# A change to a kernel

A Trainium2 kernel in raw Bass. Each change is traced through the code before it is run; then its result is given, and at the end why.

## The inputs

From the reference program:

~~~python
kernel_name = 'mk_adaln_d2_jaxref_r8_3ee3b4'
~~~

The reference program's inputs, by name, type and shape:

~~~text
L0_attn_x: float32 [1, 2048, 256]
L0_attn_Wq: float32 [256, 256]
L0_attn_bq: float32 [256]
L0_attn_Wk: float32 [256, 256]
L0_attn_bk: float32 [256]
L0_attn_Wv: float32 [256, 256]
L0_attn_bv: float32 [256]
L0_ffn_router_w: float32 [8, 256]
L0_ffn_gate_w: float32 [8, 256, 176]
L0_ffn_up_w: float32 [8, 256, 176]
L0_ffn_down_w: float32 [8, 176, 256]
L0_ffn_s_gate_w: float32 [256, 352]
L0_ffn_s_gate_b: float32 [352]
L0_ffn_s_up_w: float32 [256, 352]
L0_ffn_s_up_b: float32 [352]
L0_ffn_s_down_w: float32 [352, 256]
L0_ffn_s_down_b: float32 [256]
L0_c: float32 [1, 256]
L0_wmod: float32 [256, 1536]
L1_attn_A_l: float32 [32, 32]
L1_attn_r_l: float32 [1]
L1_attn_B_l: float32 [32, 32]
L1_attn_C_l: float32 [32, 32]
L1_ffn_weight: float32 [256, 256]
L1_ffn_bias: float32 [256]
L1_c: float32 [1, 256]
L1_wmod: float32 [256, 1536]
~~~

## The kernel

This version passes the check below. Parts that the changes do not touch are left out, as marked.

~~~python
import struct
from contextlib import ExitStack
import concourse.bass as bass
import numpy as np
from concourse import mybir
F32 = mybir.dt.float32
BF16 = mybir.dt.bfloat16
F32R = mybir.dt.float32r
ALU = mybir.AluOpType
ACT = mybir.ActivationFunctionType
AX = mybir.AxisListType
P = 128
T, D = 2048, 256
KT = D // P
NT = T // P
CH = 512
NC = T // CH
TPC = CH // P
H, DH = 16, 16
G = 4
NG = H // G
NU = NC * NG
MT = T // P
BLK = 6
KR = BLK * DH
NM = 3
Q_PART = (0, 0, 1, 0, 2, 1)
K_PART = (0, 1, 0, 2, 0, 1)
VW = 32
E, I, SI = 8, 176, 352
IE = E * I // P
IA = E * I + SI
NI = -(-IA // P)
LAST = IA - (NI - 1) * P
DX = 32
CR = 32
EARLY = 4
UP_PIECES = (0, EARLY, 9)
EPS = 1e-5
LEAD = 5
PROJECTIONS = [("k", 0), ("k", 1), ("q", 0), ("k", 2), ("k", 3), ("q", 1), ("q", 2), ("q", 3)]
ITEMS = [(which, c, ft) for which, c in PROJECTIONS for ft in range(KT)]
EASY = 10
FILL = [("v", 0), ("v", 1), ("i", 10), ("i", 11)] + [("v", i) for i in range(2, 8)] + [("i", n) for n in range(12, 16)]
AHEAD = 2
TURN_MAX = MT + 1 - LEAD
MI = G * TPC
def build(nc, x_in, wq, bq, wk, bk, wv, bv, routerT, gate_w, up_w, down_w, sg_w, sg_b, su_w, su_b,
          sd_w, sd_b, c0, wmod0, AT, r_l, BT, CT, w1, b1, c1, wmod1, out):
    ctx = ExitStack()
    base = -(-nc.sbuf_base // 64) * 64
    top = [base]
    def region(nbytes):
        at = top[0]
        top[0] += -(-nbytes // 32) * 32
        assert top[0] <= nc.sbuf_usable_end, top[0]
        return at
    def at(name, shape, dt, offset):
        return nc.alloc_sbuf_tensor_at(name, shape, dt, offset=offset)
    def new(name, shape, dt=F32):
        n = int(np.prod(shape[1:])) * (2 if dt == BF16 else 4)
        return at(name, shape, dt, region(n))
    with ctx:
        x = new("x", [P, NT, D])
        hT_reg = region(KT * T * 4)
        ident = new("ident", [P, P])
        wv_reg = region((KT + 1) * D * 4)
        wv_sb = at("wv_sb", [P, KT, D], F32, wv_reg)
        bv_row = at("bv_row", [P, D], F32, wv_reg + KT * D * 4)
        sel = at("sel", [3 * CR, E * I], BF16, wv_reg)
        rows0 = new("rows0", [P, 4, D])
        GCA, GSA, GA, GB = range(4)
        mcol = [new(f"mcol{n}", [P, 12]) for n in range(2)]
        mv0, rs0 = new("mv0", [P, NT, 2]), new("rs0", [P, NT])
        mv1, rs1 = new("mv1", [P, TPC, 2]), new("rs1", [P, TPC])
        bn_st = new("bn_st", [P, TPC, 6])
        veps = new("veps", [P, TPC])
        m05 = new("m05", [P, TPC])
        ones = new("ones", [P, P])
        c_col = [new(f"c_col{n}", [P, KT]) for n in range(2)]
        c_sil = [new(f"c_sil{n}", [P, KT]) for n in range(2)]
        bq_col, bk_col = new("bq_col", [P, KT]), new("bk_col", [P, KT])
        mxp = new("mxp", [P, MI, 2])
        nmx = new("nmx", [P, MI])
        nm32, nmr = new("nm32", [MI, P]), new("nmr", [MI, P])
        nmp = new("nmp", [MI, NM, P], BF16)
        rec = new("rec", [P, TPC, G])
        rw = new("rw", [P, KT, E])
        rw_hi, rw_lo = new("rw_hi", [P, KT, E], F32R), new("rw_lo", [P, KT, E], F32R)
        bg, bu = new("bg", [P, NI]), new("bu", [P, NI])
        AT_sb, BT_sb, CT_sb = new("AT_sb", [DX, DX]), new("BT_sb", [DX, DX]), new("CT_sb", [DX, DX])
        r_col = new("r_col", [P, 1])
        wq_sb = new("wq_sb", [P, KT, D])
        k_reg = region(H * T * 2)
# ... lines 95 to 98 left out
        v_reg = region(MT * H * VW * 4)
        hT = at("hT", [P, KT, T], F32, hT_reg)
        kst = at("kst", [P, H, T], BF16, k_reg)
# ... lines 102 to 110 left out
        att_u = at("att_u", [P, TPC, G, DH], F32, e_reg + 4096)
        xt = at("xt", [P, D], F32, e_reg + 5120)
        vp = at("vp", [P, MT, H, VW], F32, v_reg)
# ... lines 114 to 118 left out
        SPARE = H * T * 2 // 4
# ... lines 120 to 166 left out
        ps = ctx.enter_context(nc.psum_tensor("ps", [P, 8, CH], F32))
# ... lines 168 to 182 left out
        v_ps, v_s, vb_s, vconst = sem("v_ps"), sem("v_s"), sem("vb_s"), sem("vconst")
# ... lines 184 to 187 left out
        nmT_ps, nmT_s, nm_step, nm_s = sem("nmT_ps"), sem("nmT_s"), sem("nm_step"), sem("nm_s")
# ... lines 189 to 230 left out
        def pair(ap):
            return ap.unsqueeze(1).to_broadcast([P, 2, D])
# ... lines 233 to 235 left out
        def _(sp):
# ... lines 237 to 241 left out
            sp.dma_start(bv_row[:], bv.unsqueeze(0).to_broadcast([P, D])).then_inc(wv_in, 16)
# ... lines 243 to 250 left out
            def load_k(g, sem_):
                for b in range(BLK):
                    sp.dma_start(kst[DH * b:DH * (b + 1), G * g:G * (g + 1), :],
                                 kd[K_PART[b]].rearrange("(h d) n -> d h n", d=DH)[:, G * g:G * (g + 1), :]
                                 ).then_inc(sem_, 16)
            def load_q(g, c):
                for b in range(BLK):
                    sp.dma_start(qst[DH * b:DH * (b + 1), g, :, :],
                                 qd[Q_PART[b]].rearrange("(h d) n -> d h n", d=DH)[:, G * g:G * (g + 1), bass.ts(c, CH)]
# ... lines 260 to 269 left out
            def store_items(lo, hi):
                for n in range(lo, hi):
                    which, c, ft = ITEMS[n]
                    sp.wait_ge(split_s, n + 1)
                    if which == "k":
# ... lines 275 to 290 left out
            sp.wait_ge(nm_s, 1)
            store_max(0)
            sp.wait_ge(nm_in, 16 * NM)
            for v in range(2, G):
                load_q(v, 0)
                sp.wait_ge(q_in, 16 * BLK * (v + 1))
                sp.wait_ge(nm_s, v)
                store_max(v - 1)
                sp.wait_ge(nm_in, 16 * NM * v)
            for v in range(G, NU):
# ... lines 301 to 304 left out
                sp.wait_ge(nm_s, v)
# ... lines 306 to 309 left out
            sp.wait_ge(nm_s, NU)
# ... lines 311 to 322 left out
            sp.dma_start(sdb_row[:], sd_b.unsqueeze(0).to_broadcast([P, D])).then_inc(l1_in, 16)
            sp.dma_start(b1_row[:], b1.unsqueeze(0).to_broadcast([P, D])).then_inc(l1_in, 16)
# ... lines 325 to 333 left out
        def _(pe):
            def mod_columns(n, wmod_n, bank, cols):
                for j in cols:
                    for k in range(KT):
                        last = nc.tensor.matmul(ps[:, bank, j:j + 1], wmod_n[:, k, P * j:P * (j + 1)],
                                                c_sil[n][:, k:k + 1], start=k == 0, stop=k == KT - 1)
                last.then_inc(mcol_ps, 1)
            def mod_row(wmod_n, cb_n, j, bank):
                for k in range(KT):
                    last = nc.tensor.matmul(ps[:, bank, :], cb_n[:, k, :], wmod_n[:, k, CH * j:CH * (j + 1)],
# ... lines 344 to 354 left out
            def project(n, parts=range(2)):
                which, c, ft = ITEMS[n]
                w = wk_sb if which == "k" else wq_sb
# ... lines 358 to 366 left out
            def project_v(i, parts=range(2)):
                if i >= 2 and 0 in parts:
                    pe.wait_ge(v_s, i - 1)
# ... lines 370 to 376 left out
            def fill(i, parts=range(2)):
                which, n = FILL[i]
                if which == "v":
                    project_v(n, parts)
                else:
                    project(n, parts)
# ... lines 383 to 407 left out
            for i in range(AHEAD):
                fill(i)
# ... lines 410 to 418 left out
            def max_row(v, bank):
                pe.wait_ge(nmx_s, v + 1)
                nc.tensor.transpose(ps[0:MI, bank, 0:P], nmx[:], ident[:]).then_inc(nmT_ps, 1)
            def unit(u, g, ahead, first=False, extra={}, banks=(4, 5, 6)):
                pe.wait_ge(nm_in, (u + 1) * (16 * NM))
                for t in range(MT):
                    run = (t + LEAD < MI and ahead >= 1) or (t + LEAD >= MI and ahead >= 2)
                    nxt = t + LEAD < MI
                    i = (t + LEAD) % MI
                    v, vg = (u + 1, (g + 1) % NG) if nxt else (u + 2, (g + 2) % NG)
                    if run and i == 0:
                        pe.wait_ge(q_in, (u + 3) * (16 * BLK))
                    pairs = v * (2 * MI) + 2 * i
                    late = t == 4 and not first
                    place = (2, 3) if late else (1, 1) if t == TURN_MAX and ahead >= 1 else (1, 2)
                    for k in range(G):
                        n = G * t + k
                        turn_max = k == 1 and t == TURN_MAX and ahead >= 1
                        if turn_max:
                            pe.wait_ge(p_s, u * (G * MT) + n - len(banks) + 1)
                            max_row(u + 1, banks[n % len(banks)])
                        for p in range(2):
                            if run and place[p] == k:
                                if late and p == 0:
                                    pe.wait_ge(oT_s, u)
                                maxima(vg, i, p, pairs + p)
                        if turn_max:
                            pe.wait_ge(nmT_s, u + 2)
                        if n >= len(banks):
                            pe.wait_ge(p_s, u * (G * MT) + n - len(banks) + 1)
                        elif n == 0 and not first:
                            pe.wait_ge(p_s, u * (G * MT))
                        nc.tensor.matmul(ps[:, banks[n % len(banks)], :], kst[0:KR + NM, G * g + k, P * t:P * (t + 1)],
                                         qst[0:KR + NM, g, k, :], start=True, stop=True).then_inc(sc_ps, 1)
                    if t == 0 and not first:
                        weigh((g - 1) % NG, MT - 1)
                    if t >= 1:
                        if t == 1 and not first:
                            pe.wait_ge(o_s, u)
                        weigh(g, t - 1)
                    if t == 3 and not first:
                        pe.wait_ge(o_s, u)
                        if ahead >= 1:
                            pe.wait_ge(mx_read, pairs + 1)
                        for j in range(TPC):
                            last = nc.tensor.transpose(ps[:, 0, P * j:P * (j + 1)], o_sb[:, P * j:P * (j + 1)], ident[:])
                        last.then_inc(oT_ps, 1)
                    for work in extra.get(t, ()):
                        work()
            def weigh(g, t):
                for k in range(G):
# ... lines 470 to 483 stand in the diff
            pe.wait_ge(q_in, 16 * BLK * 2)
            for i in range(LEAD):
                for p in range(2):
# ... lines 487 to 492 stand in the diff
            pe.wait_ge(q32_s, len(ITEMS))
            pe.wait_ge(kst_in[2], 32 * BLK)
            unit(0, 0, 2, first=True)
            with pe.Fori(0, NC - 1) as c:
                for g in range(1, NG + 1):
                    unit(c * NG + g, g % NG, 2)
            def turn(q, ft, bank):
                pe.wait_ge(xh_s, TPC * (q + 1))
                for j in range(TPC):
                    last = nc.tensor.transpose(ps[:, bank, P * j:P * (j + 1)], xh1[:, j, P * ft:P * (ft + 1)], ident[:])
                last.then_inc(tr_ps, 1)
            def turn1(c, ft):
                def work():
                    if c or ft:
                        pe.wait_ge(h_full_s, KT * c + ft)
                    turn(ln(1, c), ft, 1)
                return work
            def hT_pair(part, k, c):
                return (hT_hi[:, k, bass.ts(c, CH)], hT_lo[:, bass.ds((c * KT + k) * CH, CH)])[part]
            def logits(c, bank, col):
                pe.wait_ge(h_lo_s, KT * (c + 1))
                pe.wait_ge(rw_s, 2)
                for j in range(TPC):
                    n = 0
                    for k in range(KT):
                        lo_at = (c * KT + k) * CH + P * j
                        for a, b in ((hT_hi[:, k, CH * c + P * j:CH * c + P * (j + 1)], rw_hi),
                                     (hT_hi[:, k, CH * c + P * j:CH * c + P * (j + 1)], rw_lo),
                                     (hT_lo[:, lo_at:lo_at + P], rw_hi)):
                            last = nc.tensor.matmul(ps[:, bank, col + E * j:col + E * (j + 1)], a, b[:, k, :],
                                                    start=n == 0, stop=n == 3 * KT - 1)
                            n += 1
                last.then_inc(lg_ps, 1)
            def turn_combine(c, bank):
                pe.wait_ge(ce_s, c + 1)
                for j in range(TPC):
                    last = nc.tensor.matmul(ps[0:3 * CR, bank, P * j:P * (j + 1)],
                                            ce3[:, j, :, :].rearrange("p a e -> p (a e)"), ident_bf[:], start=True, stop=True)
                last.then_inc(ce_ps, 1)
            def combine_in_bank0(c):
                pe.wait_ge(oT_s, NU - 1)
                if c:
                    pe.wait_ge(ceT_s, c)
# ... lines 536 to 543 left out
            def down(n, it, c_read):
# ... lines 545 to 547 left out
                for part, (a, b) in enumerate(((hid_hi, wd_hi), (hid_hi, wd_lo), (hid_lo, wd_hi))):
# ... lines 549 to 651 left out
            def l1_uw(c):
                pe.wait_ge(ux_s, 1)
                pe.wait_ge(hc_s, 2)
                for n, w in enumerate((BT_sb, CT_sb)):
# ... lines 656 to 735 left out
                for h in range(2):
                    end_turn(m, h)
                for h in range(2):
                    end_product(m, h, w, done)
        @block.scalar
        def _(act):
            act.dma_start(c_col[0][:], c0.rearrange("o (k p) -> p (o k)", p=P), allow_slow_non_contiguous=True).then_inc(c0_in, 16)
            wmod_v = wmod0.rearrange("(k p) n -> p k n", p=P)
            for j in range(3):
                cols = slice(CH * j, CH * (j + 1))
                act.dma_start(wmod_sb[:, :, cols], wmod_v[:, :, cols]).then_inc(mod_in if j else mod_a, 16)
            act.wait_ge(c0_in, 16)
            nc.scalar.activation(c_sil[0][:], c_col[0][:], ACT.Silu).then_inc(c_ready, 1)
            small = [(bk_col[:], bk.rearrange("(k p) -> p k", p=P)), (bq_col[:], bq.rearrange("(k p) -> p k", p=P)),
                     (c_col[1][:], c1.rearrange("o (k p) -> p (o k)", p=P)),
                     (rw[:], routerT.rearrange("(k p) e -> p k e", p=P)),
                     (AT_sb[:], AT), (BT_sb[:], BT), (CT_sb[:], CT), (r_col[:], r_l.unsqueeze(0).to_broadcast([P, 1]))]
            for dst, src in small:
                act.dma_start(dst, src, allow_slow_non_contiguous=True).then_inc(small_in, 16)
            act.wait_ge(bias0, 1)
            n_small = len(small)
            for b_sb, b in ((bg, sg_b), (bu, su_b)):
                act.dma_start(b_sb[:, IE:NI - 1], b[0:(NI - 1 - IE) * P].rearrange("(t p) -> p t", p=P),
                              allow_slow_non_contiguous=True).then_inc(small_in, 16)
                act.dma_start(b_sb[0:LAST, NI - 1:NI], b[(NI - 1 - IE) * P:SI].unsqueeze(1)).then_inc(small_in, 16)
            act.wait_ge(small_in, 16 * (n_small + 4))
            nc.scalar.activation(c_sil[1][:], c_col[1][:], ACT.Silu).then_inc(c_ready, 1)
            def parts_of(n):
                which, c, ft = ITEMS[n]
                return (kp if which == "k" else qp)[:, ft, :, CH * c:CH * (c + 1)]
            def middle(n):
                if n < EASY:
                    act.wait_ge(r_s, n + 1)
                else:
                    act.wait_ge(r2_s, n - EASY + 1)
                nc.scalar.activation(parts_of(n)[:, 1], res[:, n % 2, :], ACT.Copy).then_inc(mid_s, 1)
            def item(n):
                which, c, ft = ITEMS[n]
                bias = (bk_col if which == "k" else bq_col)[:, ft:ft + 1]
                act.wait_ge(proj_ps, n + 1)
                nc.scalar.activation(parts_of(n)[:, 0], ps[:, 4 + n % 2, :], ACT.Identity, bias=bias)
                nc.scalar.activation(q32[:, n % 2, :], ps[:, 4 + n % 2, :], ACT.Identity, bias=bias).then_inc(q32_s, 1)
            for n in range(EASY):
                item(n)
                if n:
                    middle(n - 1)
            middle(EASY - 1)
            act.wait_ge(mrow_ready, 1)
            for which, n in FILL:
                if which == "v":
                    act.wait_ge(v_ps, n + 1)
                    nc.scalar.activation(vp[:, 2 * n:2 * n + 2, :, 0:DH].rearrange("p j h d -> p (j h) d"),
                                         ps[:, 6 + n % 2, :].rearrange("p (j h d) -> p (j h) d", j=2, h=H),
                                         ACT.Copy).then_inc(v_s, 1)
                else:
                    item(n)
                    middle(n)
            def max_rows(v, bank):
                act.wait_ge(nmT_ps, v + 1)
                act.wait_ge(nm_s, v)
                nc.scalar.activation(nm32[:], ps[0:MI, bank, 0:P], ACT.Copy).then_inc(nmT_s, 1)
            def leave_output(u):
                act.wait_ge(pv_s, (u + 1) * MT)
                nc.scalar.activation(o_sb[:], ps[:, 7, :], ACT.Copy).then_inc(o_s, 1)
            def leave_transposed(u, bank=0):
                act.wait_ge(oT_ps, u + 1)
                if isinstance(u, int) and u == NU - 1:
                    act.wait_ge(att_s, u)
                else:
                    act.wait_ge(nm_s, u + 2)
                nc.scalar.activation(o_tm[:].rearrange("p j k w -> p (j k w)"), ps[:, bank, :], ACT.Copy).then_inc(oT_s, 1)
            def router_exp(c):
                act.wait_ge(lg_s, c + 1)
                nc.scalar.activation(pr[:], lg[:], ACT.Exp).then_inc(exp_s, 1)
            def unit(u, first, ahead, extra={}, banks=(4, 5, 6)):
                for t in range(MT):
                    if t in extra:
                        router_exp(extra[t])
                    if t == 1 and not first:
                        leave_output(u - 1)
                    if t == 4 and not first:
                        leave_transposed(u - 1)
                    for k in range(G):
                        if k == 1 and t == TURN_MAX and ahead >= 1:
                            max_rows(u + 1, banks[(G * t + k) % len(banks)])
                        act.wait_ge(sc_ps, u * (G * MT) + G * t + k + 1)
                        if k == 0 and not (first and t < 2):
                            act.wait_ge(pv_s, u * MT + t - 1)
                        nc.scalar.activation(prob[:, t % 2, k, :], ps[:, banks[(G * t + k) % len(banks)], :], ACT.Exp,
                                             scale=DH ** -0.5).then_inc(p_s, 1)
            max_rows(0, 2)
            act.wait_ge(kd_out, 16 * KT * NC)
            unit(0, True, 2)
            with act.Fori(1, NU - 2) as u:
                unit(u, False, 2)
            unit(NU - 2, False, 1)
            unit(NU - 1, False, 0, extra={3: 0, 9: 1, 14: 2}, banks=(4, 5, 6, 3))
            leave_output(NU - 1)
            def up_rounded(i):
                nc.scalar.activation(wu_hi[:, :, up_piece(i)], wu_raw[:, :, up_piece(i)], ACT.Copy).then_inc(wu_hi_s, 1)
            act.wait_ge(ffw_in[1], 48)
            up_rounded(0)
            leave_transposed(NU - 1, 5)
            act.wait_ge(ffw_in[2], 48)
            nc.scalar.activation(wd_hi[:, 0:EARLY, :], wd_raw[:, 0:EARLY, :], ACT.Copy).then_inc(wd_hi_s, 1)
            def chunk(c, slots, first=False):
                for it in range(NI):
                    rows = P if it < NI - 1 else LAST
                    n = c * NI + it
                    act.wait_ge(g_ps, n + 1)
                    if not (first and it < 2):
                        act.wait_ge(t_s, n - 1)
                    nc.scalar.activation(sig[0:rows, it % 2, :], ps[0:rows, it % 2, :], ACT.Silu,
                                         bias=bg[0:rows, it:it + 1]).then_inc(sig_s, 1)
                    if it < IE:
                        act.wait_ge(full_s, c * IE + it + 1)
                    else:
                        act.wait_ge(t_s, n + 1)
                    if not (first and it < 2):
                        act.wait_ge(hid_used, n - 1)
                    nc.scalar.activation(hid_hi[0:rows, it % 2, :], hid[0:rows, it % 2, :], ACT.Copy).then_inc(hid_hi_s, 1)
                    for work in slots.get(it, ()):
                        work(c)
            def l1_modulate(n, ft):
                def work(c):
                    if isinstance(c, int) and c == 1 and n == 2 and ft == 0:
                        act.wait_ge(mcol_ready, 3)
                    col = 0 if n == 2 else 6
                    act.wait_ge(tr_ps, KT * ln(n, c - 1) + ft + 1)
                    nc.scalar.activation(hTc[:, ft, :], ps[:, 5, :], ACT.Identity,
                                         scale=mcol[1][:, col + 2 + ft:col + 3 + ft],
                                         bias=mcol[1][:, col + ft:col + 1 + ft]).then_inc(hc_s, 1)
                return work
            def relu_scores(c):
                act.wait_ge(s1_ps, 1)
                nc.scalar.activation(att[:].rearrange("p k m -> p (k m)"), ps[:, 5, :], ACT.Relu).then_inc(relu_s, 1)
            chunk(0, {0: [lambda c: up_rounded(1)], 1: [lambda c: up_rounded(2)], 7: [lambda c: router_exp(NC - 1)]},
# ... lines 873 to 887 left out
        def _(dve):
# ... lines 889 to 926 left out
            def broadcast_c(n, cb_n):
                for k in range(KT):
                    last = nc.vector.tensor_copy(cb_n[:, k, :], c_sil[n][:, k:k + 1].to_broadcast([P, P]))
                last.then_inc(cb_ready, 1)
            def columns(n, bank, lo, hi, ready):
                dve.wait_ge(mcol_ps, ready)
                then(nc.vector.tensor_copy(mcol[n][:, lo:hi], ps[:, bank, lo:hi]))
                for a in (2, 8):
                    if lo <= a < hi:
                        last = nc.vector.tensor_scalar(mcol[n][:, a:a + 2], mcol[n][:, a:a + 2], 1.0, None, ALU.add)
                last.then_inc(mcol_ready, 1)
            def modulate(c):
                for ft in range(KT):
                    dve.wait_ge(tr_ps, KT * c + ft + 1)
                    nc.vector.tensor_scalar(hT[:, ft, CH * c:CH * (c + 1)], ps[:, ft, :], mcol[0][:, 2 + ft:3 + ft],
                                            mcol[0][:, ft:1 + ft], ALU.mult, ALU.add).then_inc(hT_s, 1)
            def gate_row(dst, src, tmp):
# ... lines 944 to 946 left out
                then(nc.vector.scalar_tensor_tensor(dst, tmp, -1.0, dst, ALU.add, ALU.mult))
            def shift_rows(mr, rows):
                then(nc.vector.scalar_tensor_tensor(rows[:, GCA, :], mr[:, 1, :], 1.0, rows[:, GA, :], ALU.add, ALU.mult))
                return nc.vector.tensor_tensor(rows[:, GSA, :], mr[:, 0, :], rows[:, GA, :], ALU.mult)
            def residue(n):
                which, c, ft = ITEMS[n]
                dve.wait_ge(q32_s, n + 1)
                if n >= 2:
                    dve.wait_ge(split_s, n - 1)
                hi = (kp if which == "k" else qp)[:, ft, 0, CH * c:CH * (c + 1)]
                nc.vector.tensor_tensor(res[:, n % 2, :], q32[:, n % 2, :], hi, ALU.subtract).then_inc(r_s, 1)
# ... lines 958 to 973 left out
            residue(0)
            residue(1)
            modulate(2)
            for n in range(2, 6):
                residue(n)
            modulate(3)
            for n in range(6, EASY):
                residue(n)
# ... lines 982 to 993 left out
            def negative_max(v):
                dve.wait_ge(mx_read, (v + 1) * (2 * MI))
                dve.wait_ge(nmT_ps, v)
                nc.vector.tensor_reduce(nmx[:], mxp[:], AX.X, ALU.max, negate=True).then_inc(nmx_s, 1)
            def invert_sums(u):
                dve.wait_ge(oT_s, u + 1)
                nc.vector.reciprocal(rec[:], o_tm[:, :, :, DH]).then_inc(rec_s, 1)
            def unit(u, first, ahead, extra={}):
                for t in range(MT):
                    i = (t + LEAD) % MI
                    v = u + 1 if t + LEAD < MI else u + 2
                    run = (t + LEAD < MI and ahead >= 1) or (t + LEAD >= MI and ahead >= 2)
                    if run:
                        for p in range(2):
                            if i == 0 and p == 0:
                                dve.wait_ge(nmx_s, v)
                            reduce_pair(i, p, v * (2 * MI) + 2 * i + p)
                    if t + LEAD == MI - 1 and ahead >= 1:
# ... lines 1012 to 1016 left out
            for i in range(MI):
# ... lines 1018 to 1021 left out
            for i in range(LEAD):
                for p in range(2):
                    reduce_pair(i, p, 2 * MI + 2 * i + p)
# ... lines 1025 to 1027 left out
            def halves(c, ft, bank):
# ... lines 1029 to 1035 left out
                nc.vector.tensor_scalar(hT_hi[:, ft, CH * c:CH * (c + 1)], ps[:, bank, :], scale, shift,
                                        ALU.mult, ALU.add).then_inc(h_hi_s, 1)
                nc.vector.tensor_scalar(h32[ft][:], ps[:, bank, :], scale, shift, ALU.mult, ALU.add).then_inc(h_full_s, 1)
# ... lines 1039 to 1043 left out
            def router(c, bank, col):
                all_e = [P, TPC, E]
                logit = ps[:, bank, col:col + TPC * E].rearrange("p (t e) -> p t e", e=E)
# ... lines 1047 to 1049 left out
                nc.vector.tensor_tensor(lg[:], ce[:], r4[:].unsqueeze(2).to_broadcast(all_e), ALU.subtract).then_inc(lg_s, 1)
                dve.wait_ge(exp_s, c + 1)
                rt_then(nc.vector.tensor_reduce(r4[:], pr[:], AX.X, ALU.add))
                rt_then(nc.vector.reciprocal(r4b[:], r4[:]))
                rt_then(nc.vector.tensor_tensor(pr[:], pr[:], r4b[:].unsqueeze(2).to_broadcast(all_e), ALU.mult))
                other = pr[:].unsqueeze(2).to_broadcast([P, TPC, E, E])
                own = pr[:].unsqueeze(3).to_broadcast([P, TPC, E, E])
# ... lines 1057 to 1059 left out
                rt_then(nc.vector.tensor_tensor(cmp2[:], cmp2[:], tri[:].unsqueeze(1).to_broadcast([P, TPC, E, E]), ALU.mult))
                rt_then(nc.vector.tensor_tensor(cmp1[:], cmp1[:], cmp2[:], ALU.add))
                rt_then(nc.vector.tensor_reduce(rank[:], cmp1[:], AX.X, ALU.add))
                rt_then(nc.vector.scalar_tensor_tensor(ce[:], rank[:], 2.0, pr[:], ALU.is_lt, ALU.mult))
                rt_then(nc.vector.tensor_reduce(r4[:], ce[:], AX.X, ALU.add))
                rt_then(nc.vector.reciprocal(r4b[:], r4[:]))
                rt_then(nc.vector.tensor_tensor(ce[:], ce[:], r4b[:].unsqueeze(2).to_broadcast(all_e), ALU.mult))
# ... lines 1067 to 1072 left out
            def combine_rows(c, bank):
                dve.wait_ge(ce_ps, c + 1)
                nc.vector.tensor_copy(ceT[:, CH * c:CH * (c + 1)], ps[0:3 * CR, bank, :]).then_inc(ceT_s, 1)
# ... lines 1076 to 1107 left out
            def chunk(c, slots, first=False):
                for it in range(NI):
# ... lines 1110 to 1116 left out
                    nc.vector.scalar_tensor_tensor(full, ps[0:rows, 2 + it % 2, :], bu[0:rows, it:it + 1],
                                                   sig[0:rows, it % 2, :], ALU.add, ALU.mult).then_inc(t_s, 1)
# ... lines 1119 to 1127 left out
            def gate_sums(c):
                dve.wait_ge(hid_used, (c + 1) * NI)
                gb = rows0[:, GB, :].unsqueeze(1).to_broadcast([P, TPC, D])
# ... lines 1131 to 1143 left out
            def columns_of_l1(c):
                dve.wait_ge(row_s, 3)
                for n in range(2):
                    piece = mrow1[:, 3 * n:3 * n + 2, :].rearrange("p a (k n) -> p (a k) n", k=KT)
                    then(nc.vector.tensor_tensor(diag[:, 4 * n:4 * n + 4, :], piece,
                                                 ident[:].unsqueeze(1).to_broadcast([P, 4, P]), ALU.mult))
                    then(nc.vector.tensor_reduce(mcol[1][:, 6 * n:6 * n + 4], diag[:, 4 * n:4 * n + 4, :], AX.X, ALU.add))
                for a in (2, 8):
                    last = nc.vector.tensor_scalar(mcol[1][:, a:a + 2], mcol[1][:, a:a + 2], 1.0, None, ALU.add)
# ... lines 1153 to 1171 left out
            def first_tokens(c):
                dve.wait_ge(xh_s, TPC * (ln(2, 0) + 1))
                then(nc.vector.scalar_tensor_tensor(ux[:], mrow1[0:DX, 1, :], 1.0, xh1[0:DX, 0, :], ALU.add, ALU.mult))
                nc.vector.tensor_tensor(ux[:], ux[:], mrow1[0:DX, 0, :], ALU.add).then_inc(ux_s, 1)
# ... lines 1176 to 1179 left out
            def add_product(c, half, ready, read, done, row):
                d = c - 1
                dve.wait_ge(ready, 2 * d + half + 1)
                nc.vector.tensor_tensor(yt2[:], ps[:, 5, :].rearrange("p (j d) -> p j d", j=2),
                                        rows1[:, row, :].unsqueeze(1).to_broadcast([P, 2, D]), ALU.mult).then_inc(read, 1)
                dve.wait_ge(read, 2 * d + half + 1)
                xs = x_cols(d * TPC + 2 * half, 2)
                nc.vector.tensor_tensor(xs, xs, yt2[:].rearrange("p j d -> p (j d)"), ALU.add).then_inc(done, 1)
# ... lines 1188 to 1205 left out
            def attend_a(c):
# ... lines 1207 to 1210 left out
                nc.vector.tensor_tensor(x_cols(0, 2), x_cols(0, 2), yt2[:].rearrange("p j d -> p (j d)"), ALU.add).then_inc(za_s, 1)
                dve.wait_ge(za_s, 1)
            def binarise(c):
                then(nc.vector.tensor_reduce(alpha[:], w1_sb[:], AX.X, ALU.add, apply_absolute_value=True))
                then(nc.vector.tensor_scalar(alpha[:], alpha[:], 1.0 / D, None, ALU.mult))
                then(nc.vector.tensor_scalar(bw[:], w1_sb[:], 0.0, 2.0, ALU.is_ge, ALU.mult))
                for k in range(KT):
                    ins = nc.vector.tensor_scalar(bw[:, k, :], bw[:, k, :], -1.0, alpha[:, k:k + 1], ALU.add, ALU.mult)
                ins.then_inc(bw_step, 1)
            def binarise_end(c):
                dve.wait_ge(bw_step, 1)
                then(nc.vector.tensor_tensor(bw[:], bw[:], w1_sb[:], ALU.subtract))
                nc.vector.tensor_tensor(bw[:], bw[:], w1_sb[:], ALU.add).then_inc(bw_s, 1)
# ... lines 1224 to 1261 left out
            def end_add(h, bank, row, ready, read, done):
                dve.wait_ge(ready, h + 1)
                nc.vector.tensor_tensor(two(hid[:, h, :]), two(ps[:, bank, :]), pair(row), ALU.mult).then_inc(read, 1)
                dve.wait_ge(read, h + 1)
                nc.vector.tensor_tensor(x[:, half_tiles(h), :], x[:, half_tiles(h), :], two(hid[:, h, :]),
                                        ALU.add).then_inc(done, 1)
# ... lines 1268 to 1272 left out
            for h in range(2):
                nc.vector.tensor_tensor(two(hid[:, h, :]), two(ps[:, 6 + h, :]), pair(rows0[:, GB, :]), ALU.mult).then_inc(e_sum, 1)
                dve.wait_ge(e_sum, h + 1)
                nc.vector.tensor_tensor(x[:, half_tiles(h), :], x[:, half_tiles(h), :], two(hid[:, h, :]),
                                        ALU.add).then_inc(e_x, 1)
# ... lines 1278 to 1286 left out
            nc.vector.tensor_tensor(tmp, tmp, pair(rows1[:, GSA, :]), ALU.add).then_inc(e_res, 1)
            dve.wait_ge(e_res, 2)
            nc.vector.tensor_tensor(x[:, half_tiles(0), :], x[:, half_tiles(0), :], tmp, ALU.add).then_inc(e_res, 1)
# ... lines 1290 to 1298 left out
                dve.wait_ge(e_xb, h + 1)
                end_add(h, 2 + h, rows1[:, GB, :], e_f_ps, e_f_read, e_f)
        @block.gpsimd
        def _(pool):
            setup = [0]
            def then(ins):
                setup[0] += 1
                ins.then_inc(res_step, 1)
                pool.wait_ge(res_step, setup[0])
            then(nc.gpsimd.memset(m05[:], -0.5))
            then(nc.gpsimd.memset(ident[:], 0.0))
            nc.gpsimd.affine_select(ident[:], ident[:], [[-1, P]], ALU.not_equal, 1.0, base=0,
                                    channel_multiplier=1).then_inc(consts, 1)
            pool.wait_ge(consts, 1)
            one_pair = struct.unpack("<f", struct.pack("<I", 0x3F803F80))[0]
            nc.gpsimd.memset(ones[:], one_pair).then_inc(ones_s, 1)
            def deviation(n, c):
                q = ln(n, c)
                cols = slice(TPC * c, TPC * (c + 1)) if n == 0 else slice(0, TPC)
                mv, rs = (mv0, rs0) if n == 0 else (mv1, rs1)
                pool.wait_ge(var_s, TPC * (q + 1))
                nc.gpsimd.tensor_scalar(veps[:], mv[:, cols, 1], EPS, None, ALU.add).then_inc(veps_s, 1)
                pool.wait_ge(veps_s, q + 1)
                nc.gpsimd.tensor_tensor(rs[:, cols], veps[:], m05[:], ALU.pow).then_inc(rs_s, 1)
                pool.wait_ge(rs_s, q + 1)
            for c in range(NC):
                deviation(0, c)
            def residue(n):
                which, c, ft = ITEMS[n]
                pool.wait_ge(q32_s, n + 1)
                pool.wait_ge(split_s, n - 1)
                hi = (kp if which == "k" else qp)[:, ft, 0, CH * c:CH * (c + 1)]
                nc.gpsimd.tensor_tensor(res[:, n % 2, :], q32[:, n % 2, :], hi, ALU.subtract).then_inc(r2_s, 1)
            def last_part(n):
                which, c, ft = ITEMS[n]
                pool.wait_ge(mid_s, n + 1)
                parts = (kp if which == "k" else qp)[:, ft, :, CH * c:CH * (c + 1)]
                nc.gpsimd.tensor_tensor(parts[:, 2], res[:, n % 2, :], parts[:, 1], ALU.subtract).then_inc(split_s, 1)
            for n in range(EASY):
                last_part(n)
            pool.wait_ge(proj_ps, EASY)
            pool.wait_ge(mrow_ready, 1)
            nc.gpsimd.memset(vp[:, :, :, DH + 1:VW], 0.0)
            nc.gpsimd.memset(vp[:, :, :, DH], 1.0).then_inc(vconst, 1)
            pool.wait_ge(vconst, 1)
            pool.wait_ge(wv_in, 32)
            for which, n in FILL:
                if which == "v":
                    pool.wait_ge(v_s, n + 1)
                    v_n = vp[:, 2 * n:2 * n + 2, :, 0:DH]
                    nc.gpsimd.tensor_tensor(v_n, v_n, bv_row[:].rearrange("p (h d) -> p h d", h=H).unsqueeze(1)
                                            .to_broadcast([P, 2, H, DH]), ALU.add).then_inc(vb_s, 1)
                else:
                    residue(n)
                    last_part(n)
            def split_max(v):
                pool.wait_ge(nmT_s, v + 1)
                pool.wait_ge(nm_in, v * (16 * NM))
                nc.gpsimd.tensor_copy(nmp[:, 0, :], nm32[:]).then_inc(nm_step, 1)
                pool.wait_ge(nm_step, v * 3 + 1)
                nc.gpsimd.tensor_tensor(nmr[:], nm32[:], nmp[:, 0, :], ALU.subtract).then_inc(nm_step, 1)
                pool.wait_ge(nm_step, v * 3 + 2)
                nc.gpsimd.tensor_copy(nmp[:, 1, :], nmr[:]).then_inc(nm_step, 1)
                pool.wait_ge(nm_step, v * 3 + 3)
                nc.gpsimd.tensor_tensor(nmp[:, 2, :], nmr[:], nmp[:, 1, :], ALU.subtract).then_inc(nm_s, 1)
            def residual(lo, hi):
                for t in range(lo, hi):
                    then(nc.gpsimd.tensor_scalar(xt[:], x[:, t, :], mv0[:, t, 0:1], rs0[:, t:t + 1],
                                                 ALU.subtract, ALU.mult))
                    then(nc.gpsimd.tensor_tensor(xt[:], xt[:], rows0[:, GCA, :], ALU.mult))
                    then(nc.gpsimd.tensor_tensor(xt[:], xt[:], rows0[:, GSA, :], ALU.add))
                    then(nc.gpsimd.tensor_tensor(x[:, t, :], x[:, t, :], xt[:], ALU.add))
            def add_attention(u, c, g):
                pool.wait_ge(rec_s, u + 1)
                nc.gpsimd.tensor_tensor(att_u[:], o_tm[:, :, :, 0:DH], rec[:].unsqueeze(3).to_broadcast([P, TPC, G, DH]),
                                        ALU.mult).then_inc(att_step, 1)
                pool.wait_ge(att_step, u * 2 + 1)
                w = G * DH
                flat = att_u[:].rearrange("p j k d -> p j (k d)")
                nc.gpsimd.tensor_tensor(flat, flat, rows0[:, GA, w * g:w * (g + 1)].unsqueeze(1).to_broadcast([P, TPC, w]),
                                        ALU.mult).then_inc(att_step, 1)
                pool.wait_ge(att_step, u * 2 + 2)
                dst = x[:, c * TPC:(c + 1) * TPC, w * g:w * (g + 1)]
                nc.gpsimd.tensor_tensor(dst, dst, flat, ALU.add).then_inc(att_s, 1)
            split_max(0)
            pool.wait_ge(nm_s, 1)
            pool.wait_ge(split_s, KT * NC)
            pool.wait_ge(kd_out, 16 * KT * NC)
            residual(0, NT // 2)
            split_max(1)
            pool.wait_ge(nm_s, 2)
            residual(NT // 2, NT)
            def router_constants():
                then(nc.gpsimd.memset(sel[:], 1.0))
                for a in range(3):
                    s_a = sel[CR * a:CR * (a + 1), :]
                    then(nc.gpsimd.affine_select(s_a, s_a, [[1, E * I]], ALU.is_ge, 0.0, base=0, channel_multiplier=-I))
                    then(nc.gpsimd.affine_select(s_a, s_a, [[-1, E * I]], ALU.is_ge, 0.0, base=I - 1, channel_multiplier=I))
                nc.gpsimd.tensor_copy(rw_hi[:], rw[:]).then_inc(rw_s, 1)
                pool.wait_ge(rw_s, 1)
                nc.gpsimd.tensor_tensor(rw_lo[:], rw[:], rw_hi[:].bitcast(F32), ALU.subtract).then_inc(rw_s, 1)
            def router_tables():
                then(nc.gpsimd.memset(ce3[:], 0.0))
                then(nc.gpsimd.tensor_copy(ident_bf[:], ident[:]))
                then(nc.gpsimd.memset(tri[:], 1.0))
                nc.gpsimd.affine_select(tri[:], tri[:], [[1, E], [-1, E]], ALU.is_gt, 0.0, base=0,
                                        channel_multiplier=0).then_inc(sel_s, 1)
                pool.wait_ge(sel_s, 1)
            def gate_rounded():
                pool.wait_ge(ffw_in[0], 48)
                for k in range(KT):
                    nc.gpsimd.tensor_copy(wg_hi[:, k, :], wg_raw[:, k, :]).then_inc(wg_s, 1)
            def gate_rest():
                pool.wait_ge(wg_s, KT)
                for k in range(KT):
                    nc.gpsimd.tensor_tensor(wg_lo[:, k, :], wg_raw[:, k, :], wg_hi[:, k, :].bitcast(F32),
                                            ALU.subtract).then_inc(wg_s, 1)
            def input_rest(c):
                for ft in range(KT):
                    i = KT * c + ft
                    pool.wait_ge(h_full_s, i + 1)
                    nc.gpsimd.tensor_tensor(hT_lo[:, CH * i:CH * (i + 1)], h32[ft][:],
                                            hT_hi[:, ft, CH * c:CH * (c + 1)].bitcast(F32), ALU.subtract).then_inc(h_lo_s, 1)
            for u in range(NU - 1):
                if u == NU - 2:
                    input_rest(0)
                    deviation(1, 1)
                    input_rest(1)
                    deviation(1, 2)
                add_attention(u, u // NG, u % NG)
                pool.wait_ge(att_s, u + 1)
# ... lines 1430 to 1439 left out
                if u + 2 < NU:
                    split_max(u + 2)
                    pool.wait_ge(nm_s, u + 3)
# ... lines 1443 to 1458 left out
            def add_down_bias(c):
                xs = x[:, TPC * c:TPC * (c + 1), :]
                nc.gpsimd.tensor_tensor(xs, xs, gsd[:].unsqueeze(1).to_broadcast([P, TPC, D]), ALU.add).then_inc(xsd_s, 1)
# ... lines 1462 to 1464 left out
            for d in range(NC - 1):
                pool.wait_ge(y_read, d + 1)
                xs = x[:, TPC * d:TPC * (d + 1), :]
                nc.gpsimd.tensor_tensor(xs, xs, xh1[:], ALU.add).then_inc(y_s, 1)
                deviation(2, d)
                pool.wait_ge(xh_s, TPC * (ln(2, d) + 1))
                for j in range(TPC):
# ... lines 1472 to 1474 left out
                    nc.gpsimd.tensor_tensor(xt1[:], xt1[:], rows1[:, GSA, :], ALU.add).then_inc(res1_step, 1)
                    pool.wait_ge(res1_step, 3 * t - d + 2)
                    ins = nc.gpsimd.tensor_tensor(x[:, t, :], x[:, t, :], xt1[:], ALU.add)
# ... lines 1478 to 1490 left out
                nc.gpsimd.tensor_tensor(xs, xs, gb1[:].unsqueeze(1).to_broadcast([P, TPC, D]), ALU.add).then_inc(xb_s, 1)
                add_down_bias(d + 1)
            def end_deviation(m, h):
# ... lines 1494 to 1496 left out
                nc.gpsimd.tensor_scalar(veps[:, cols], mv1[:, cols, 1], EPS, None, ALU.add).then_inc(e_veps, 1)
# ... lines 1498 to 1507 left out
            nc.gpsimd.tensor_tensor(tmp, tmp, pair(rows1[:, GSA, :]), ALU.add).then_inc(e_step, 1)
            pool.wait_ge(e_step, 2)
            nc.gpsimd.tensor_tensor(xs, xs, tmp, ALU.add).then_inc(e_res1, 1)
            for h in range(2):
                end_deviation(1, h)
            for h in range(2):
                pool.wait_ge(e_xh, 4 + 2 * (h + 1))
                xs = x[:, half_tiles(h), :]
                nc.gpsimd.tensor_tensor(xs, xs, pair(gb1[:]), ALU.add).then_inc(e_xb, 1)
# ... lines 1517 to 1540 left out
~~~

## The check

Each version is built for the chip and then run in the instruction-level simulator with its race detector on. The run must end, and the outputs must be finite and agree with the reference within bounds. A version can fail by a data race, a semaphore race, a deadlock, NaN or inf, wrong values, a read of memory that it has not written, or a refusal by the build. The simulator fills memory that was never written with NaN and refuses most reads of bytes that still belong to an earlier tile.

## Change 1, to the kernel above

~~~diff
--- before.py
+++ after.py
@@ -470,14 +470,17 @@
                     last = nc.tensor.matmul(ps[VW * k:VW * (k + 1), 7, :], vp[:, t, G * g + k, :], prob[:, t % 2, k, :],
                                             start=t == 0, stop=t == MT - 1)
                 last.then_inc(pv_s, 1)
+            def fill_beside(i, p):
+                f = AHEAD + i // 3 * 2 + i % 3
+                if i % 3 < 2 and f < len(FILL):
+                    fill(f, (p,))
             pe.wait_ge(kst_in[0], 16 * BLK)
             pe.wait_ge(q_in, 16 * BLK)
             pe.wait_ge(mrow_read, 1)
             for i in range(MI):
                 for p in range(2):
                     maxima(0, i, p, 2 * i + p)
-                    if i + AHEAD < len(FILL):
-                        fill(i + AHEAD, (p,))
+                    fill_beside(i, p)
             pe.wait_ge(mx_read, 2 * MI)
             max_row(0, 2)
             pe.wait_ge(kst_in[1], 16 * BLK)
@@ -487,6 +490,7 @@
                     if i == 0 and p == 1:
                         pe.wait_ge(nmT_s, 1)
                     maxima(1, i, p, 2 * MI + 2 * i + p)
+                    fill_beside(MI + i, p)
             pe.wait_ge(vb_s, MT // 2)
             pe.wait_ge(vconst, 1)
             pe.wait_ge(kst_one, 16 * NM)
~~~

### Trace

1. Inventory.
   - Hunk 1a adds `fill_beside(i, p)`, which picks `f = AHEAD + i // 3 * 2 + i % 3` and calls `fill(f, (p,))` only when `i % 3 < 2` and `f < len(FILL)`.
   - Hunk 1b replaces the one-fill-per-`i` call in the `maxima(0, ...)` loop with `fill_beside(i, p)`.
   - Hunk 2 adds `fill_beside(MI + i, p)` after `maxima(1, ...)` in the `range(LEAD)` loop.
   - Touched through `fill`: banks 4 to 7, semaphores `proj_ps`, `v_ps`, `v_s` among others. No allocation, shape or operand changes.

2. Constants. `MI = G * TPC` = 4 * 4 = 16 and `LEAD` = 5. `FILL` has 2 + 2 + 6 + 4 = 14 entries: indices 0 to 3 are v0, v1, i10, i11; 4 to 9 are v2 to v7; 10 to 13 are i12 to i15. Fills 0 and 1 are issued whole by `for i in range(AHEAD)`.

3. Is each fill from 2 to 13 issued once and in order? In the first loop: i=0 gives f=2, i=1 gives 3, i=2 none, i=3 gives 4, i=4 gives 5, i=6 gives 6, i=7 gives 7, i=9 gives 8, i=10 gives 9, i=12 gives 10, i=13 gives 11, i=15 gives 2+10+0 = 12. In the second loop, argument 16 gives 2+10+1 = 13; 17 has remainder 2 and is skipped; 18 gives 14, which is not below 14; 19 gives 15 and 20 is skipped. Nothing is missed or repeated, and the order agrees with the consumers' `for which, n in FILL`. Coverage and order hold.

4. What moved across what? Before, f=13 came at i=11 of the first loop, ahead of `max_row(0, 2)`. Now f=13, which is `("i", 15)`, stands behind `pe.wait_ge(mx_read, 2 * MI)`, `max_row(0, 2)`, the `kst_in[1]` and `q_in` waits, and inside the loop that holds `pe.wait_ge(nmT_s, 1)`.

5. Can `max_row(0, 2)` itself be reached? It waits on `nmx_s` 1, produced by `negative_max(0)` on VectorE after 32 pair reads. On the printed lines that chain needs `maxima(0, ...)` only, and its `nmT_ps` wait is for 0. No printed line there needs fill 13, so this part closes; the VectorE and DMA lines left out are not guessed at.

6. Second loop, first trip, in TensorE order. For i=0, p=0: `maxima(1, 0, 0, 32)`, then `fill_beside(16, 0)`, which is `project(15, (0,))`. For i=0, p=1: `if i == 0 and p == 1: pe.wait_ge(nmT_s, 1)`, then `maxima(1, 0, 1, 33)`, then `fill_beside(16, 1)`, which is `project(15, (1,))`. So the wait sits between the two halves of item 15.

7. Who raises `nmT_s` to 1? Only `max_rows` on ScalarE: `nc.scalar.activation(nm32[:], ps[0:MI, bank, 0:P], ACT.Copy).then_inc(nmT_s, 1)`. Its first call, `max_rows(0, 2)`, stands after ScalarE's whole `FILL` loop. The last entry of that loop is `item(15)`, beginning with `act.wait_ge(proj_ps, n + 1)`, that is `proj_ps >= 16`.

8. Can `proj_ps` reach 16 before the second half? ITEMS has 16 entries and the count per item is one, as `act.wait_ge(proj_ps, n + 1)` shows. The body of `project` is left out in its incrementing lines. `item` reads all 512 columns of bank 4 + n % 2 after that one wait, so a meaningful increment belongs to the finishing half, part 1. An increment already in part 0 would let ScalarE read an unfinished bank, and nothing printed supports that.

9. Does ScalarE have a way round? Its instructions come from one program, and the Trainium skill says its queue is strict FIFO, with waits performed in the stream. `max_rows(0, 2)` cannot pass `item(15)`. TensorE likewise does not bring the later part-1 matmuls before the semaphore wait: the skill's reorder window covers only weight loads, while matmuls stay in program order.

10. The cycle: TensorE waits for `nmT_s >= 1`; ScalarE, ahead of producing it, waits for `proj_ps >= 16`; that increment comes from `project(15, (1,))`, queued behind TensorE's wait. In the old order fill 13 ended before `max_row(0, 2)`, so ScalarE could drain its loop.

11. Remaining places. Fill 12 (item 14, bank 4) completes at i=15 of the first loop, so only item 15 is caught. The later `pe.wait_ge(q32_s, len(ITEMS))` also depends on item 15 but is never reached. Bank 5 for item 15 is not used by the score units until after that wait, so no race precedes the stall.

12. Weighing: the cycle needs no particular timing and holds on every schedule. Its one unprinted link is the place of the `proj_ps` increment, which ScalarE's read of the whole bank after that one wait puts at the end of the item. The forecast is a hang at `pe.wait_ge(nmT_s, 1)`.

Verdict before the run: it deadlocks (chance of passing: 4 in 100).

### Result

The version deadlocked.

~~~text
DeadlockException: Deadlock detected!
simulate(): machine quiescent with 20 timeline(s) still parked — deadlock:
  core 0 I-230: parked on SemWait { wait: SyncWait { sync_type: semaphore, id: 133, ant_name: Some("split_s"), wait_mode: sem_ge_imm, wait_value: Some(16), wait_reg: None }, receive_overhead_ns: 0 }
  core 0 I-5619: parked on SemWait { wait: SyncWait { sync_type: semaphore, id: 129, ant_name: Some("proj_ps"), wait_mode: sem_ge_imm, wait_value: Some(16), wait_reg: None }, receive_overhead_ns: 8 }
  core 0 I-7003: parked on SemWait { wait: SyncWait { sync_type: semaphore, id: 146, ant_name: Some("mx_ps"), wait_mode: sem_ge_imm, wait_value: Some(34), wait_reg: None }, receive_overhead_ns: 7 }
[cut]
~~~

## Trying a fix

Step 10 found it. In the message, cut after three waits, `proj_ps` 16 is ScalarE's `item(15)`, `mx_ps` 34 likely pair 33 behind TensorE's stopped wait, and `split_s` 16 item 15's store. Part 1 must precede the `nmT_s` wait; `maxima(1, 0, 1, 33)` must stay after it.

~~~diff
--- before.py
+++ after.py
@@ -488,8 +488,8 @@
             for i in range(LEAD):
                 for p in range(2):
+                    fill_beside(MI + i, p)
                     if i == 0 and p == 1:
                         pe.wait_ge(nmT_s, 1)
                     maxima(1, i, p, 2 * MI + 2 * i + p)
-                    fill_beside(MI + i, p)
             pe.wait_ge(vb_s, MT // 2)
             pe.wait_ge(vconst, 1)
~~~

Both halves of item 15 now precede the `nmT_s` wait, so `proj_ps` can reach 16 and ScalarE can run `max_rows(0, 2)`. The wait still guards pair 33, and no count or fill order changes. Item 15 remains later than originally, after `max_row(0, 2)`; a left-out load or buffer reuse that relied on the old place could still show a race. The later `q32_s` wait protects bank 5, so passing is likely. Chance of passing: 90 in 100.

The patched version passed the check.

The pass confirms that the build, values and race check hold with both halves of item 15 ahead of the `nmT_s` wait; the patched version was not run on a chip. The patch cures the fault and keeps the spread of fills. It gives up only the order inside each step of the second loop, where the half fill now comes before `maxima`. Moving ScalarE's `max_rows(0, 2)` ahead of `item(15)` would also break the printed cycle.

## Why change 1 failed

A wait must not precede, on its own engine, work that the wait's producer itself waits for; the rule follows from each engine's program order in the code. Before the change every fill was issued ahead of `max_row(0, 2)`, so ScalarE could finish its `FILL` loop. The Trainium skill's page on debugging hangs names unsatisfiable semaphore waits as a cause of hangs, so a chip would hang too (not run).

The trace in hindsight. The forecast of a deadlock was right. Steps 6, 7 and 10 decided it and hold. Step 8 rested on left-out lines of `project`, placing the `proj_ps` increment in part 1; the result bears it out, since part 0 was already ahead of the wait. Step 5 left VectorE and DMA lines open; if the parked `mx_ps` 34 wait is pair 33's, as is likely, pair 32 was already counted, and TensorE issues that pair only after `max_row(0, 2)`. Step 11's bank 5 point was not settled by the first run, which stopped too early; the patched version passed with no race reported, and the printed `q32_s` wait on `len(ITEMS)` covers the score units.

To carry over. When a change moves work past a wait on the same engine, follow the wait's producer back through its own program order, and check that it does not first wait for the moved work.
